# Graph transformer layer: two attention stages, gated MLP and routed experts

A Trainium2 kernel in raw Bass, and a series of changes to it. Each change is traced through the code, then its result is given.

The kernel runs one layer over 384 tokens of width 1024, with a separate instruction stream for each engine and semaphore counts kept by `Tally`, which `repeat` carries through `Fori` loops. Weights arrive as quarters of [128, 1024] in a ring of slots in `raw`; the scalar engine writes the float32r part into `wsp[:, 0, slot, :]` and raises `w_hi`, and the vector engine writes the remainder into `wsp[:, 1, slot, :]` and raises `w_lo`. The tensor engine waits for `w_lo` in `open_quarter`, runs three passes over high and low parts, and raises `w_started` on the first matmul of a quarter, which `prep` uses to decide when a slot may be refilled. The down projection keeps three quarters in use for all three token tiles and signals `down_ready` after each tile. The expert stage takes ten slots of 128 rows through `rowbuf`, `h_buf` and `y_buf`, storing each slot to `ys_dram` and counting stores in `y_out`.

## The inputs

The reference program's inputs, by name, type and shape:

~~~text
x: float32 [384, 1024]
src: int32 [6144]
dst: int32 [6144]
edge_type_5: int32 [6144]
L0_gnn_edge_type_weights: float32 [4]
L0_gnn_wq: float32 [1024, 1024]
L0_gnn_bq: float32 [1024]
L0_gnn_wk: float32 [1024, 1024]
L0_gnn_bk: float32 [1024]
L0_gnn_wv: float32 [1024, 1024]
L0_gnn_bv: float32 [1024]
L0_gnn_wiq: float32 [1024, 1024]
L0_gnn_biq: float32 [1024]
L0_gnn_wik: float32 [1024, 1024]
L0_gnn_bik: float32 [1024]
L0_gnn_wiv: float32 [1024, 1024]
L0_gnn_biv: float32 [1024]
L0_gnn_wo: float32 [1024, 1024]
L0_gnn_bo: float32 [1024]
L0_mix_Wqkv: float32 [1024, 3072]
L0_mix_bqkv: float32 [3072]
L0_mix_Wg: float32 [1024, 341]
L0_mix_bg: float32 [341]
L0_mix_Wu: float32 [1024, 341]
L0_mix_bu: float32 [341]
L0_mix_Wd: float32 [341, 1024]
L0_mix_bd: float32 [1024]
L0_mix_g1: float32 [1024]
L0_mix_b1: float32 [1024]
L0_mix_g2: float32 [1024]
L0_mix_b2: float32 [1024]
L0_ffn_switch_w: float32 [1024, 8]
L0_ffn_switch_b: float32 [8]
L0_ffn_w1: float32 [8, 1024, 512]
L0_ffn_b1: float32 [8, 512]
L0_ffn_w2: float32 [8, 512, 1024]
L0_ffn_b2: float32 [8, 1024]
~~~

## The kernel

This version passes the check below. Parts that the changes do not touch are left out, as marked.

~~~python
from contextlib import ExitStack, contextmanager
import concourse.bass as bass
from concourse import mybir
ALU = mybir.AluOpType
ACT = mybir.ActivationFunctionType
F32 = mybir.dt.float32
F32R = mybir.dt.float32r
I32 = mybir.dt.int32
AX_X = mybir.AxisListType.X
P = 128
N = 384
NT = N // P
D = 1024
KT = D // P
HEADS = 16
PAIRS = HEADS // 2
DH = D // HEADS
E_EDGES = 6144
EC = E_EDGES // P
GROUP = 3
PIECES = EC // GROUP
FH = 341
FHT = 3
EXPERTS = 8
F = 512
SLOTS = (N - EXPERTS) // P + EXPERTS
RING = 4
HALF = 512
NONE = -1.0e30
PASSES = ((0, 0), (0, 1), (1, 0))
B_MQ, B_MK, B_Q, B_K, B_V, B_IQ, B_IK, B_IV, B_G, B_U = 0, 8, 16, 24, 32, 40, 48, 56, 64, 67
NBIAS = 70
C_ID, C_TRI, C_ONE, C_W8, C_SLOT, C_EXP = 0, 128, 256, 384, 392, 392 + SLOTS * EXPERTS
C_SPARE = C_EXP + 1
NCONST = C_SPARE + EC
R_LOGIT, R_MAX, R_NMAX, R_EXP, R_SUM, R_PROB, R_HOT, R_FIRST, R_RANK, R_TOTAL, R_POS = range(11)
Q_MQ, Q_MK, Q_MV, Q_GQ, Q_GK, Q_GV, Q_GU = 0, 8, 16, 24, 32, 40, 48
Q_DOWN = Q_GU + 2 * FHT
Q_PAIR = Q_DOWN + 3
Q_WO = Q_PAIR + 3 * PAIRS
Q_MOE = Q_WO + 8
QE = 8
class Tally:
    def __init__(self, n=0):
        self.n, self.i, self.per = n, None, 0
    @property
    def value(self):
        return self.n if self.i is None else self.i * self.per + self.n
    def add(self, n=1):
        self.n += n
        return self.value
@contextmanager
def repeat(engine, times, per):
    first = {t: t.n for t in per}
    with engine.Fori(0, times) as i:
        for t, n in per.items():
            t.i, t.per = i, n
        yield i
    for t, n in per.items():
        assert t.n == first[t] + n, (t.n, first[t], n)
        t.n, t.i = first[t] + n * times, None
def slot_of(q):
    if q < Q_PAIR:
        return q % RING
    if q < Q_WO:
        return 1 + (q - Q_PAIR) % 3
    return (q - Q_WO) % RING
def graph_layer(nc, x, rowb, cols, consts, later, src_rows, dst_rows, src_cols, dst_cols, type_cols,
                type_weights, w_stream, w_experts, switch_w, b12, out):
    with ExitStack() as ctx:
        def sb(name, shape, dt=F32):
            return ctx.enter_context(nc.sbuf_tensor(name, shape, dt))
        def sem(name):
            return ctx.enter_context(nc.semaphore(name))
# ... lines 75 to 86 left out
        vt = sb("vt", [P, N])
        diag = sb("diag", [P, P])
        rowbuf = sb("rowbuf", [P, 2, D])
        bias = sb("bias", [P, NBIAS])
        cst = sb("cst", [P, NCONST])
        swt = sb("swt", [P, KT, EXPERTS])
        sbias = sb("sbias", [P, NT * EXPERTS])
        ones_r = sb("ones_r", [P, 2], F32R)
        slot_hot = sb("slot_hot", [P, P], F32R)
        ei = sb("ei", [P, 3, EC], I32)
        ef = sb("ef", [P, 6, EC])
        eidx = sb("eidx", [P, EC], I32)
        tw = sb("tw", [P, 4, 4])
        dup = sb("dup", [P, EC])
        stats = sb("stats", [P, NT, 2, 6])
        mv = sb("mv", [P, NT, 2])
        rs = sb("rs", [P, NT, 2])
        half = sb("half", [P, 1])
        den = sb("den", [P, 2 * NT])
        smx = sb("smx", [P, 2, NT])
        snm = sb("snm", [P, 2, NT])
        ssum = sb("ssum", [P, 2, NT])
        sinv = sb("sinv", [P, 2, NT])
        rt = sb("rt", [P, 11, NT * EXPERTS])
        cum = sb("cum", [P, 4, 12])
        slotc = sb("slotc", [P, SLOTS, EXPERTS])
        slote = sb("slote", [P, 3, SLOTS])
        posi = sb("posi", [P, NT], I32)
        rowi = sb("rowi", [P, SLOTS], I32)
        ident = cst[:, C_ID:C_ID + P]
        tri = cst[:, C_TRI:C_TRI + P]
        ones = cst[:, C_ONE:C_ONE + P]
        maskflat = maskb[:].rearrange("p t n -> p (t n)")
        probs = work[:].rearrange("p (s t n) -> p s t n", s=2, t=NT)
        edge_rows = [rowbuf[:].rearrange("p a b -> p (a b)")[:, 768 * n:768 * (n + 1)].bitcast(I32)
                     .rearrange("p (a b) -> p a b", a=2) for n in range(2)]
        codes = work[:, 0:N]
# ... lines 124 to 129 left out
        ps = ctx.enter_context(nc.psum_tensor("ps", [P, 8, HALF], F32))
        table = nc.dram_tensor("edge_table", [N * N + P * EC, 1], F32).ap()
        xs_dram = nc.dram_tensor("slot_x", [SLOTS * P, D], F32).ap()
        ys_dram = nc.dram_tensor("slot_y", [SLOTS * P, D], F32).ap()
# ... lines 134 to 150 left out
        hid_hi, hid_lo = sem("hid_hi"), sem("hid_lo")
        down_ready, down_sum, mix_done = sem("down_ready"), sem("down_sum"), sem("mix_done")
        s_ready, s_max, s_exp, s_norm = sem("s_ready"), sem("s_max"), sem("s_exp"), sem("s_norm")
        pt_ready, pt_hi, pt_lo = sem("pt_ready"), sem("pt_hi"), sem("pt_lo")
# ... lines 155 to 177 left out
        def set_banks(t):
            return ps[:, 2 + 2 * t:4 + 2 * t, :].rearrange("p a (b c) -> p (a b) c", c=P)
        def whole(a):
            return ps[:, a:a + 2, :].rearrange("p a b -> p (a b)")
# ... lines 182 to 187 left out
            def load(row, slot, split):
                if split is not None:
                    sp.wait_ge(w_lo, split)
                sp.dma_start(raw[:, slot, :], w_stream[bass.ds(row, P), :]).then_inc(raw_in[slot], 16)
            def load_piece(first, buf, read):
                for k, r in enumerate((src_rows, dst_rows)):
                    if read is not None:
                        sp.wait_ge(piece_done, read)
                    sp.dma_start(edge_rows[buf][:, k, :],
                                 r[bass.ds(first, N)].partition_broadcast(P)).then_inc(piece_in[buf], 16)
# ... lines 198 to 221 left out
            def expert_rows(s, first):
                r = sp.value_load(rowi[0:1, bass.ds(s, 1)], min_val=0, max_val=(EXPERTS - 1) * QE * P)
                return [sp.snap(r + (first + j) * P) for j in range(4)]
            def load_expert(row, j, split):
                sp.wait_ge(w_lo, split)
                sp.dma_start(raw[:, j, :], w_experts[bass.ds(row, P), :]).then_inc(raw_in[j], 16)
# ... lines 228 to 241 left out
        def _(pool):
            step, rows_in = Tally(), Tally()
            R_BV, R_G1, R_B1, R_BD, R_G2, R_B2, R_BO, R_SW = range(8)
            def then(ins):
                ins.then_inc(pool_step, 1)
                pool.wait_ge(pool_step, step.add())
            def load_row(k, buf):
                pool.dma_start(rowbuf[:, buf, :], rowb[k].partition_broadcast(P)).then_inc(rowb_in, 16)
                rows_in.add(16)
# ... lines 251 to 256 left out
            def rstd(t, n):
                pool.wait_ge(stats_done, n + 1)
                then(nc.gpsimd.tensor_scalar(rs[:, t, 0:1], mv[:, t, 1:2], 1e-5, None, ALU.add))
                nc.gpsimd.tensor_tensor(rs[:, t, 1:2], rs[:, t, 0:1], half[:], ALU.pow).then_inc(rstd_done, 1)
# ... lines 261 to 306 left out
            for s in range(SLOTS):
                pool.dma_start(xs_dram[s * P:(s + 1) * P, :], rowbuf[:, 0, :]).then_inc(zero_out, 16)
            pool.wait_ge(zero_out, 16 * SLOTS)
            load_row(R_G2, 0)
            load_row(R_B2, 1)
# ... lines 312 to 330 left out
            for t in range(NT):
                rstd(t, 3 * NT + t)
            pool.wait_ge(zero_out, 16 * SLOTS)
            pool.wait_ge(pos_done, 1)
            for t in range(NT):
                pool.wait_ge(x2_done, t + 1)
                src = rowbuf[:, t, :] if t < 2 else work[:, 0:D]
                pool.indirect_dma_start(
                    out=xs_dram, out_offset=bass.IndirectOffsetOnAxis(ap=posi[:, t:t + 1], axis=0),
                    in_=src, in_offset=None).then_inc(xs_out, 16)
            pool.wait_ge(y_out, 16 * SLOTS)
            for t in range(NT):
                dst = rowbuf[:, t, :] if t < 2 else work[:, 0:D]
# ... lines 344 to 347 left out
        def _(act):
# ... lines 349 to 352 left out
            def prep(slot):
                act.wait_ge(raw_in[slot], used[slot].add(16))
                if q_no.i is not None or q_no.n >= RING:
                    act.wait_ge(w_started, q_no.value - 1)
                nc.scalar.activation(wsp[:, 0, slot, :], raw[:, slot, :], ACT.Copy).then_inc(w_hi, 1)
                q_no.add()
            def acc_part(dst, rows, b):
                bank = acc.n % 2
                act.wait_ge(acc_ready, acc.add())
                nc.scalar.activation(dst, ps[rows, bank, 0:N], ACT.Identity, bias=b).then_inc(acc_hi, 1)
# ... lines 363 to 373 left out
            def elu_step(m, j):
                bank = acc.n % 2
                if acc.i is not None or acc.n:
                    act.wait_ge(acc_free, acc.value)
                act.wait_ge(acc_ready, acc.add())
                b = bias[:, bass.ds(m + B_MQ, 1)]
                nc.scalar.activation(elu_e, ps[:, bank, 0:N], ACT.Exp, bias=b).then_inc(elu_parts, 1)
                nc.scalar.activation(elu_r, ps[:, bank, 0:N], ACT.Relu, bias=b).then_inc(elu_parts, 1)
                prep((j + 2) % RING)
                act.wait_ge(acc_free, acc.value)
                return acc.n
            def elu_hi_part(big, m):
                nc.scalar.activation(feat[big][:, 0, bass.ds(m, 1), :], elu_s, ACT.Copy).then_inc(elu_hi, 1)
            for j in range(RING):
                elu_step(j, j)
                elu_hi_part(1, j)
            with repeat(act, 1, turn) as i:
                for j in range(RING):
                    elu_step(i * RING + (RING + j), j)
                    elu_hi_part(1, i * RING + (RING + j))
            with repeat(act, 2, turn) as i:
                for j in range(RING):
                    elu_step(i * RING + (2 * RING + j), j)
# ... lines 397 to 408 left out
            for n, b0 in enumerate((B_Q, B_K, B_V)):
                with repeat(act, 2, turn) as i:
                    for j in range(RING):
                        m = i * RING + j
                        acc_part(feat[1 + n][:, 0, bass.ds(m, 1), :], everyone, bias[:, bass.ds(m + b0, 1)])
                        prep((j + 2) % RING)
            for t in range(NT):
                act.wait_ge(tr_ready, NT + t + 1)
                nc.scalar.activation(feat[0][:, 0, :, t * P:(t + 1) * P], set_banks(t), ACT.Copy).then_inc(tr_hi, 1)
            for m in range(FHT):
                bank = acc.n % 2
                act.wait_ge(acc_free, acc.value)
                act.wait_ge(acc_ready, acc.add())
                nc.scalar.activation(gate, ps[:, bank, 0:N], ACT.Silu, bias=bias[:, B_G + m:B_G + m + 1])\
                    .then_inc(acc_free, 1)
                prep(slot_of(q_no.n))
                act.wait_ge(acc_free, acc.add())
                nc.scalar.activation(pt[:, 0, m, :], hid, ACT.Copy).then_inc(hid_hi, 1)
                prep(slot_of(q_no.n))
            prep(slot_of(q_no.n))
            prep(slot_of(q_no.n))
            act.wait_ge(down_ready, NT)
            prep(slot_of(q_no.n))
            exp_no, pt_no = Tally(), Tally()
            def exps(s):
                act.wait_ge(s_max, exp_no.add())
                for t in range(NT):
                    nc.scalar.activation(probs[:, s, t, :], probs[:, s, t, :], ACT.Exp,
                                         bias=snm[:, s, t:t + 1], scale=DH ** -0.5,
                                         accum_out=ssum[:, s, t:t + 1]).then_inc(s_exp, 1)
            def pt_part(s):
                act.wait_ge(pt_ready, pt_no.add())
                nc.scalar.activation(pt[:, 0, :, :], ps[:, 2 + 3 * s:5 + 3 * s, 0:N], ACT.Copy).then_inc(pt_hi, 1)
            def head_rows(s):
                return slice(s * DH, (s + 1) * DH)
            def pair(p, first, last):
                if not first:
                    exps(0)
                    exps(1)
                acc_part(qp[:, 0, :], everyone, bias[:, bass.ds(p + B_IQ, 1)])
                prep(3)
                if not first:
                    pt_part(0)
                acc_part(kp[:, 0, :], everyone, bias[:, bass.ds(p + B_IK, 1)])
                prep(0 if last else 1)
                if not first:
                    acc_part(feat[0][head_rows(0), 0, bass.ds(p - 1, 1), :], head_rows(0), 0.0)
                    pt_part(1)
                acc.add()
                prep(1 if last else 2)
                if not first:
                    acc_part(feat[0][head_rows(1), 0, bass.ds(p - 1, 1), :], head_rows(1), 0.0)
                bank = acc.n % 2
                act.wait_ge(acc_ready, acc.add())
                nc.scalar.activation(vp[:, 0, :, :], ps[:, bank, 0:N].rearrange("p (t d) -> p t d", t=NT),
                                     ACT.Copy).then_inc(acc_hi, 1)
            pair(0, True, False)
            with repeat(act, PAIRS - 2, {q_no: 3, acc: 6, exp_no: 2, pt_no: 2,
                                         used[1]: 16, used[2]: 16, used[3]: 16}) as i:
                pair(i + 1, False, False)
            pair(PAIRS - 1, False, True)
            exps(0)
            exps(1)
# ... lines 472 to 474 left out
            for q in range(Q_WO + 2, Q_MOE):
                prep(slot_of(q))
            act.wait_ge(b12_in, 16)
            nc.scalar.activation(bigs[3][0:EXPERTS, 0, 0:F + D], work[0:EXPERTS, 0:F + D], ACT.Copy)\
# ... lines 479 to 491 left out
            nc.scalar.activation(pt[0:EXPERTS, 0, 0, :], ps[0:EXPERTS, 1, 0:N], ACT.Copy).then_inc(hott_copied, 1)
            xt, h_no, y_no, ht = Tally(2 * NT), Tally(), Tally(), Tally()
            act.wait_ge(xs_out, 16 * NT)
            act.dma_start(rowbuf[:, 0, :], xs_dram[0:P, :]).then_inc(xs_in, 16)
            def split_slot():
                act.wait_ge(tr_ready, xt.add())
                nc.scalar.activation(bigs[1][:, 0, 0:D], whole(2), ACT.Copy).then_inc(tr_hi, 1)
            def prep_x(slot):
                act.wait_ge(raw_in[slot], used[slot].add(16))
                act.wait_ge(w_started, q_no.value - 2)
                nc.scalar.activation(wsp[:, 0, slot, :], raw[:, slot, :], ACT.Copy).then_inc(w_hi, 1)
                q_no.add()
            def gelu():
                act.wait_ge(h_ready, h_no.add())
                nc.scalar.activation(h_buf, ps[:, 0, :], ACT.Gelu_apprx_tanh).then_inc(h_act, 1)
            def split_hidden():
                act.wait_ge(ht_ready, ht.add())
                nc.scalar.activation(bigs[2][:, 0, 0:F], ps[:, 1, :], ACT.Copy).then_inc(ht_hi, 1)
            def first_half_of_y(i):
                act.wait_ge(y_ready, y_no.add())
                act.wait_ge(y_out, i * 16)
                nc.scalar.activation(y_buf[:, 0:HALF], ps[:, 4, :], ACT.Copy).then_inc(y_half0, 1)
            def store_y(i):
                row = act.snap(i * P)
                act.wait_ge(y_half0, y_no.value)
                act.wait_ge(y_half1, y_no.value)
                act.dma_start(ys_dram[bass.ds(row, P), :], y_buf).then_inc(y_out, 16)
            prep_x(0)
            prep_x(1)
            split_slot()
            act.dma_start(rowbuf[:, 0, :], xs_dram[P:2 * P, :]).then_inc(xs_in, 16)
            for j in (2, 3, 0, 1):
                prep_x(j)
            gelu()
            split_slot()
            split_hidden()
            def slot_turn(i, last):
                if not last:
                    row = act.snap(i * P + 2 * P)
                    act.dma_start(rowbuf[:, 0, :], xs_dram[bass.ds(row, P), :]).then_inc(xs_in, 16)
                for j in (2, 3, 0, 1):
                    prep_x(j)
                gelu()
                if not last:
                    split_slot()
                for j in (2, 3, 0, 1):
                    prep_x(j)
                first_half_of_y(i)
                split_hidden()
                store_y(i)
            with repeat(act, SLOTS - 2, {q_no: QE, xt: 1, h_no: 1, y_no: 1, ht: 1,
                                         **{u: 32 for u in used}}) as i:
                slot_turn(i, False)
            slot_turn(SLOTS - 2, True)
            prep_x(2)
            prep_x(3)
            first_half_of_y(SLOTS - 1)
            store_y(SLOTS - 1)
        @block.vector
        def _(dve):
            q_no, step = Tally(), Tally()
            acc, hi_no = Tally(), Tally()
            everyone = slice(0, P)
            def then(ins):
                ins.then_inc(dve_step, 1)
                dve.wait_ge(dve_step, step.add())
            def lo(dst, value, hi):
                return nc.vector.tensor_tensor(dst, value, hi.bitcast(F32), ALU.subtract)
            def prep(slot):
                dve.wait_ge(w_hi, q_no.add())
                lo(wsp[:, 1, slot, :], raw[:, slot, :], wsp[:, 0, slot, :]).then_inc(w_lo, 1)
            def acc_part(dst, hi, rows, b):
                bank = acc.n % 2
                acc.add()
                dve.wait_ge(acc_hi, hi_no.add())
                nc.vector.scalar_tensor_tensor(out=dst, in0=ps[rows, bank, 0:N], scalar=b, in1=hi.bitcast(F32),
                                               op0=ALU.add, op1=ALU.subtract).then_inc(acc_free, 1)
            def statistics(t):
                for c in range(2):
                    ins = nc.vector.bn_stats(stats[:, t, c, :], tok[:, t, c * HALF:(c + 1) * HALF])
                then(ins)
                nc.vector.bn_aggr(mv[:, t, :], stats[:, t, :, :].rearrange("p a b -> p (a b)"))\
                    .then_inc(stats_done, 1)
            turn = {q_no: RING, acc: RING, hi_no: RING}
            nc.vector.memset(ones_r[:].bitcast(F32), 1.0).then_inc(ones_set, 1)
            for t in range(NT):
# ... lines 578 to 672 left out
            for n, b0 in enumerate((B_Q, B_K, B_V)):
                with repeat(dve, 2, turn) as i:
                    for j in range(RING):
                        m = i * RING + j
# ... lines 677 to 683 left out
            for m in range(FHT):
                prep(slot_of(q_no.n))
                acc.add()
                bank = acc.n % 2
                dve.wait_ge(acc_free, acc.value)
                if m:
                    dve.wait_ge(hid_lo, m)
                dve.wait_ge(acc_ready, acc.add())
                nc.vector.scalar_tensor_tensor(out=hid, in0=ps[:, bank, 0:N], scalar=bias[:, B_U + m:B_U + m + 1],
                                               in1=gate, op0=ALU.add, op1=ALU.mult).then_inc(acc_free, 1)
                prep(slot_of(q_no.n))
                dve.wait_ge(hid_hi, m + 1)
                lo(pt[:, 1, m, :], hid, pt[:, 0, m, :]).then_inc(hid_lo, 1)
            for _ in range(3):
                prep(slot_of(q_no.n))
            for t in range(NT):
                dve.wait_ge(bd_added, t + 1)
                dve.wait_ge(down_ready, t + 1)
                nc.vector.tensor_tensor(tok[:, t, :], tok[:, t, :], whole(2 + 2 * t), ALU.add).then_inc(down_sum, 1)
                dve.wait_ge(down_sum, t + 1)
                statistics(t)
            s_no, exp_no, norm_no, pt_no = Tally(), Tally(), Tally(), Tally()
            def maxima(s):
                dve.wait_ge(s_ready, s_no.add())
                for t in range(NT):
                    ins = nc.vector.tensor_tensor_reduce(
                        out=probs[:, s, t, :], in0=ps[:, 2 + 3 * s + t, 0:N], in1=maskb[:, t, :], scale=1.0,
                        scalar=3.0 * NONE, op0=ALU.add, op1=ALU.max, accum_out=smx[:, s, t:t + 1])
                then(ins)
                nc.vector.tensor_scalar(snm[:, s, :], smx[:, s, :], -DH ** -0.5, None, ALU.mult).then_inc(s_max, 1)
            def normalise(s):
                dve.wait_ge(s_exp, exp_no.add(NT))
                then(nc.vector.reciprocal(sinv[:, s, :], ssum[:, s, :]))
                for t in range(NT):
                    ins = nc.vector.tensor_scalar(probs[:, s, t, :], probs[:, s, t, :], sinv[:, s, t:t + 1],
                                                  None, ALU.mult)
                ins.then_inc(s_norm, 1)
            def pt_part(s):
                dve.wait_ge(pt_hi, pt_no.add())
                lo(pt[:, 1, :, :], ps[:, 2 + 3 * s:5 + 3 * s, 0:N], pt[:, 0, :, :]).then_inc(pt_lo, 1)
            def head_rows(s):
                return slice(s * DH, (s + 1) * DH)
            def out_part(s, p):
                f = feat[0][head_rows(s), :, bass.ds(p, 1), :]
                acc_part(f[:, 1, :, :], f[:, 0, :, :], head_rows(s), 0.0)
            def pair(p, first, last):
                if not first:
                    normalise(0)
                acc_part(qp[:, 1, :], qp[:, 0, :], everyone, bias[:, bass.ds(p + B_IQ, 1)])
                prep(3)
                if not first:
                    normalise(1)
                    pt_part(0)
                acc_part(kp[:, 1, :], kp[:, 0, :], everyone, bias[:, bass.ds(p + B_IK, 1)])
                prep(0 if last else 1)
                if not first:
                    out_part(0, p - 1)
                    pt_part(1)
                bank = acc.n % 2
                dve.wait_ge(acc_ready, acc.add())
                nc.vector.tensor_scalar(vt[:], ps[:, bank, 0:N], bias[:, bass.ds(p + B_IV, 1)], None, ALU.add)\
                    .then_inc(acc_free, 1)
                prep(1 if last else 2)
                if not first:
                    out_part(1, p - 1)
                acc_part(vp[:, 1, :, :].rearrange("p t d -> p (t d)"), vp[:, 0, :, :].rearrange("p t d -> p (t d)"),
# ... lines 750 to 752 left out
            dve.wait_ge(mask_in, 16)
            pair(0, True, False)
            with repeat(dve, PAIRS - 2, {q_no: 3, acc: 6, hi_no: 5, s_no: 2, exp_no: 2 * NT, pt_no: 2,
                                         step: 4}) as i:
                pair(i + 1, False, False)
            pair(PAIRS - 1, False, True)
            normalise(0)
            normalise(1)
# ... lines 761 to 785 left out
            def tile3(k):
                return rt[:, k, :].rearrange("p (t e) -> p t e", t=NT)
            def spread(a):
                return a.unsqueeze(2).to_broadcast([P, NT, EXPERTS])
# ... lines 790 to 816 left out
            cmp = slotc[:]
            slots = cst[:, C_SLOT:C_SLOT + SLOTS * EXPERTS].rearrange("p (s e) -> p s e", s=SLOTS)
            then(nc.vector.tensor_tensor(cmp, end.unsqueeze(1).to_broadcast([P, SLOTS, EXPERTS]), slots, ALU.is_le))
            then(nc.vector.reduce_sum(slote[:, 0, :], cmp, AX_X))
            then(nc.vector.tensor_scalar(slote[:, 1, :], slote[:, 0, :], float(EXPERTS - 1), None, ALU.min))
            then(nc.vector.tensor_scalar(slote[:, 2, :], slote[:, 1, :], cst[:, C_EXP:C_EXP + 1], None, ALU.is_equal))
            nc.vector.tensor_scalar(rowi[:], slote[:, 1, :], float(QE * P), None, ALU.mult).then_inc(route_done, 1)
            first = rt[:, R_FIRST, 0:EXPERTS]
            then(nc.vector.tensor_tensor(first, end, nblk, ALU.subtract))
# ... lines 826 to 833 left out
            then(nc.vector.reciprocal(rt[:, R_PROB, 0:NT], rt[:, R_SUM, 0:NT]))
            for t in range(NT):
                dve.wait_ge(b2_ready, t + 1)
                nc.vector.scalar_tensor_tensor(out=tok[:, t, :], in0=whole(4), scalar=rt[:, R_PROB, t:t + 1],
                                               in1=tok[:, t, :], op0=ALU.mult, op1=ALU.add).then_inc(b2_added, 1)
            xt, y_no, ht, slot_no = Tally(2 * NT), Tally(), Tally(), Tally()
            def hot_slot(s):
                nc.vector.tensor_copy(slot_hot[0:EXPERTS, :],
                                      slote[0:EXPERTS, 2, bass.ds(s, 1)].to_broadcast([EXPERTS, P]))\
                    .then_inc(slot_set, 1)
            def split_slot():
                dve.wait_ge(tr_hi, xt.add())
                lo(bigs[1][:, 1, 0:D], whole(2), bigs[1][:, 0, 0:D]).then_inc(tr_free, 1)
            def split_hidden():
                dve.wait_ge(ht_hi, ht.add())
                lo(bigs[2][:, 1, 0:F], ps[:, 1, :], bigs[2][:, 0, 0:F]).then_inc(ht_lo, 1)
            def second_half_of_y(i):
                dve.wait_ge(y_ready, y_no.add())
                dve.wait_ge(y_out, i * 16)
                nc.vector.tensor_copy(y_buf[:, HALF:D], ps[:, 5, :]).then_inc(y_half1, 1)
            prep(0)
            prep(1)
            split_slot()
            hot_slot(0)
            for j in (2, 3, 0, 1):
                prep(j)
            split_slot()
            hot_slot(1)
            split_hidden()
            def slot_turn(i, last):
                for j in (2, 3, 0, 1):
                    prep(j)
                if not last:
                    split_slot()
                    hot_slot(i + 2)
                for j in (2, 3, 0, 1):
                    prep(j)
                second_half_of_y(i)
                split_hidden()
            with repeat(dve, SLOTS - 2, {q_no: QE, xt: 1, y_no: 1, ht: 1}) as i:
                slot_turn(i, False)
            slot_turn(SLOTS - 2, True)
            prep(2)
            prep(3)
            second_half_of_y(SLOTS - 1)
            dve.wait_ge(b2_added, NT)
            for t in range(NT):
                src = rowbuf[:, t, :] if t < 2 else work[:, 0:D]
                dve.wait_ge(yg_in[t], 16)
                nc.vector.scalar_tensor_tensor(out=tok[:, t, :], in0=src, scalar=rt[:, R_PROB, t:t + 1],
                                               in1=tok[:, t, :], op0=ALU.mult, op1=ALU.add).then_inc(sum_done, 1)
        @block.tensor
        def _(pe):
            q_no, acc = Tally(), Tally()
            def open_quarter():
                pe.wait_ge(w_lo, q_no.add())
            def open_acc():
                bank = acc.n % 2
                if acc.i is not None or acc.n >= 2:
                    pe.wait_ge(acc_free, acc.value - 1)
                acc.add()
                return bank
            def feature_major(slot, moving):
                open_quarter()
                bank = open_acc()
                for k in range(KT):
                    for n, (a, b) in enumerate(PASSES):
                        ins = nc.tensor.matmul(ps[:, bank, 0:N], wsp[:, a, slot, k * P:(k + 1) * P],
                                               moving[:, b, k, :], start=(k == 0 and n == 0),
                                               stop=(k == KT - 1 and n == 2))
                        if k == 0 and n == 0:
                            ins.then_inc(w_started, 1)
                ins.then_inc(acc_ready, 1)
            def token_major(slot, j, stationary, banks, ready):
                open_quarter()
                for t in range(NT):
                    for kk in range(2):
                        k = 2 * j + kk
                        for n, (a, b) in enumerate(PASSES):
                            ins = nc.tensor.matmul(ps[:, banks + t, :], stationary[:, b, k, t * P:(t + 1) * P],
                                                   wsp[:, a, slot, kk * HALF:(kk + 1) * HALF],
                                                   start=(k == 0 and n == 0), stop=(k == KT - 1 and n == 2))
                            if t == 0 and kk == 0 and n == 0:
                                ins.then_inc(w_started, 1)
                    if j == 3:
                        ins.then_inc(ready, 1)
            turn = {q_no: RING, acc: RING}
            pe.wait_ge(const_in, 32)
            for t in range(NT):
# ... lines 923 to 937 left out
            for mt in range(NT):
                bank = open_acc()
                for k in range(KT):
                    for n, (a, b) in enumerate(PASSES):
                        ins = nc.tensor.matmul(ps[:, bank, 0:N], feat[2][:, a, k, mt * P:(mt + 1) * P],
                                               feat[1][:, b, k, :], start=(k == 0 and n == 0),
                                               stop=(k == KT - 1 and n == 2))
                ins.then_inc(acc_ready, 1)
            pe.wait_ge(acc_free, acc.value)
            pe.wait_ge(tm_lo, 2 * NT)
            pe.wait_ge(ones_set, 1)
            for t in range(NT):
# ... lines 950 to 952 left out
                for mt in range(NT):
                    for a in range(2):
                        nc.tensor.matmul(ps[:, b0 + 2, 0:2], pt[:, a, mt, t * P:(t + 1) * P], ones_r[:],
                                         start=(mt == 0 and a == 0), stop=(mt == NT - 1 and a == 1))
                for h in range(2):
                    for mt in range(NT):
                        for n, (a, b) in enumerate(PASSES):
                            ins = nc.tensor.matmul(ps[:, b0 + h, :], pt[:, a, mt, t * P:(t + 1) * P],
                                                   tokv[3][:, b, mt, h * HALF:(h + 1) * HALF],
                                                   start=(mt == 0 and n == 0), stop=(mt == NT - 1 and n == 2))
                ins.then_inc(num_ready, 1)
            for _ in range(3):
                with repeat(pe, 2, turn):
                    for j in range(RING):
                        feature_major(j, feat[0])
            pe.wait_ge(num_free, NT)
            for t in range(NT):
                pe.wait_ge(x1_done, t + 1)
                for k in range(KT):
                    ins = nc.tensor.transpose(set_banks(t)[:, k, :], tok[:, t, k * P:(k + 1) * P], ident)
                ins.then_inc(tr_ready, 1)
            pe.wait_ge(tr_free, 2 * NT)
            for q in range(Q_GU, Q_DOWN):
                feature_major(slot_of(q), feat[0])
            pe.wait_ge(hid_lo, FHT)
            for t in range(NT):
                for h in range(2):
                    for k in range(FHT):
                        blk = h * FHT + k
                        slot, kk = slot_of(Q_DOWN + blk // 2), blk % 2
                        if t == 0 and kk == 0:
                            open_quarter()
                        for n, (a, b) in enumerate(PASSES):
                            ins = nc.tensor.matmul(ps[:, 2 + 2 * t + h, :], pt[:, b, k, t * P:(t + 1) * P],
                                                   wsp[:, a, slot, kk * HALF:(kk + 1) * HALF],
                                                   start=(k == 0 and n == 0), stop=(k == FHT - 1 and n == 2))
                            if t == 0 and n == 0 and kk == 0:
                                ins.then_inc(w_started, 1)
                ins.then_inc(down_ready, 1)
            pt_no, norm_no, s_no = Tally(), Tally(), Tally()
            def transpose_probs(s):
                pe.wait_ge(s_norm, norm_no.add())
                for mt in range(NT):
                    for t in range(NT):
                        ins = nc.tensor.transpose(ps[:, 2 + 3 * s + mt, t * P:(t + 1) * P],
                                                  probs[:, s, t, mt * P:(mt + 1) * P], ident)
                ins.then_inc(pt_ready, 1)
            def attend(s):
                pe.wait_ge(pt_lo, pt_no.add())
                bank = open_acc()
                for mt in range(NT):
                    for n, (a, b) in enumerate(PASSES):
                        ins = nc.tensor.matmul(ps[:, bank, 0:N], vp[:, a, mt, :], pt[:, b, mt, :],
                                               start=(mt == 0 and n == 0), stop=(mt == NT - 1 and n == 2))
                ins.then_inc(acc_ready, 1)
            def scores(s):
                rows = slice(s * DH, (s + 1) * DH)
                for t in range(NT):
                    for n, (a, b) in enumerate(PASSES):
                        ins = nc.tensor.matmul(ps[:, 2 + 3 * s + t, 0:N], qp[rows, a, t * P:(t + 1) * P],
                                               kp[rows, b, :], start=(n == 0), stop=(n == 2))
                ins.then_inc(s_ready, 1)
            def pair(first, last):
                feature_major(1, feat[1])
                if not first:
                    transpose_probs(0)
                feature_major(2, feat[2])
                if not first:
                    attend(0)
                    transpose_probs(1)
                feature_major(3, feat[3])
                if not first:
                    attend(1)
                pe.wait_ge(acc_free, acc.value if first else acc.value - 1)
                bank = open_acc()
                for mt in range(NT):
# ... lines 1029 to 1032 left out
            pe.wait_ge(down_sum, NT)
            pair(True, False)
            with repeat(pe, PAIRS - 2, {q_no: 3, acc: 6, norm_no: 2, pt_no: 2}):
                pair(False, False)
            pair(False, True)
# ... lines 1038 to 1088 left out
            def load_tokens():
                pe.wait_ge(xs_in, xs_no.add(16))
                for k in range(KT):
                    ins = nc.tensor.transpose(whole(2)[:, k * P:(k + 1) * P], rowbuf[:, 0, k * P:(k + 1) * P], ident)
                ins.then_inc(tr_ready, 1)
            def up(first):
                pe.wait_ge(tr_free, xt.add())
                if not first:
                    pe.wait_ge(h_act, h_act_no.add())
# ... lines 1098 to 1112 left out
            def down(first):
                pe.wait_ge(ht_lo, ht_no.add())
                if not first:
                    pe.wait_ge(y_half0, y_no.add())
                    pe.wait_ge(y_half1, y_no.value)
                for j in range(4):
                    open_quarter()
# ... lines 1120 to 1129 left out
            def transpose_hidden():
                pe.wait_ge(h_act, h_act_no.value + 1)
                for k in range(F // P):
                    ins = nc.tensor.transpose(ps[:, 1, k * P:(k + 1) * P], h_buf[:, k * P:(k + 1) * P], ident)
                ins.then_inc(ht_ready, 1)
# ... lines 1135 to 1137 left out
            transpose_hidden()
            def slot_turn(first, last):
                up(False)
                if not last:
                    load_tokens()
                down(first)
                transpose_hidden()
# ... lines 1145 to 1149 left out
def _feature_quarters(w):
    k, n = w.shape
    return w.reshape(k // 128, 128, n // 128, 128).transpose(2, 1, 0, 3).reshape(-1, 1024)
def _token_quarters(w):
    k, n = w.shape
    return w.reshape(k // 256, 2, 128, n // 512, 512).transpose(3, 0, 2, 1, 4).reshape(-1, 1024)
def kernel(**inputs):
# ... lines 1157 to 1185 left out
    row8[0:NT * EXPERTS] = _np.tile(ff("switch_b"), NT)
    rowb = _np.stack([bq[2 * D:], mx("g1"), mx("b1"), mx("bd"), mx("g2"), mx("b2"), g("bo"), row8])
    r = _np.arange(P)
    consts = _np.concatenate([
        _np.eye(P), (r[:, None] < r[None, :]).astype(f32), _np.ones((P, P)),
        _np.tile(_np.arange(EXPERTS, 0, -1), (P, 1)),
        _np.tile(_np.repeat(_np.arange(SLOTS), EXPERTS), (P, 1)), r[:, None],
# ... lines 1193 to 1205 left out
    aps = [nc.dram_tensor("in_" + k, v.shape, _mybir.dt.from_np(v.dtype), kind="ExternalInput").ap()
           for k, v in arrays.items()]
    out = nc.dram_tensor("out_dram", (N, D), _mybir.dt.float32, kind="ExternalOutput").ap()
# ... lines 1209 to 1212 left out
~~~

## The check

Each version is built for the chip and then run in the instruction-level simulator with its race detector on. The run must end, and the outputs must be finite and agree with the reference within bounds. A version can fail by a data race (a PSUM bank conflict among them), a semaphore race, a deadlock, NaN or inf, wrong values, a read of memory that it has not written, or a refusal by the build. The simulator fills memory that was never written with NaN and refuses most reads of bytes that still belong to an earlier tile.

## Change 1, to the kernel above

This one passes the check and is taken as given; a later change starts from it.

~~~diff
--- before.py
+++ after.py
@@ -102,6 +102,7 @@
         mv = sb("mv", [P, NT, 2])
         rs = sb("rs", [P, NT, 2])
         half = sb("half", [P, 1])
+        waited = sb("waited", [P, 1])
         den = sb("den", [P, 2 * NT])
         smx = sb("smx", [P, 2, NT])
         snm = sb("snm", [P, 2, NT])
@@ -705,6 +706,7 @@
             s_no, exp_no, norm_no, pt_no = Tally(), Tally(), Tally(), Tally()
             def maxima(s):
                 dve.wait_ge(s_ready, s_no.add())
+                nc.vector.memset(waited[:], 0.0)
                 for t in range(NT):
                     ins = nc.vector.tensor_tensor_reduce(
                         out=probs[:, s, t, :], in0=ps[:, 2 + 3 * s + t, 0:N], in1=maskb[:, t, :], scale=1.0,
@@ -870,8 +872,9 @@
                     prep(j)
                 second_half_of_y(i)
                 split_hidden()
-            with repeat(dve, SLOTS - 2, {q_no: QE, xt: 1, y_no: 1, ht: 1}) as i:
-                slot_turn(i, False)
+            slot_turn(0, False)
+            with repeat(dve, SLOTS - 3, {q_no: QE, xt: 1, y_no: 1, ht: 1}) as i:
+                slot_turn(i + 1, False)
             slot_turn(SLOTS - 2, True)
             prep(2)
             prep(3)
~~~

## Change 2, on top of change 1

~~~diff
--- before.py
+++ after.py
@@ -528,7 +528,7 @@
             split_hidden()
             def slot_turn(i, last):
                 if not last:
-                    row = act.snap(i * P + 2 * P)
+                    row = i * P + 2 * P if isinstance(i, int) else act.snap(i * P + 2 * P)
                     act.dma_start(rowbuf[:, 0, :], xs_dram[bass.ds(row, P), :]).then_inc(xs_in, 16)
                 for j in (2, 3, 0, 1):
                     prep_x(j)
@@ -540,9 +540,10 @@
                 first_half_of_y(i)
                 split_hidden()
                 store_y(i)
-            with repeat(act, SLOTS - 2, {q_no: QE, xt: 1, h_no: 1, y_no: 1, ht: 1,
+            slot_turn(0, False)
+            with repeat(act, SLOTS - 3, {q_no: QE, xt: 1, h_no: 1, y_no: 1, ht: 1,
                                          **{u: 32 for u in used}}) as i:
-                slot_turn(i, False)
+                slot_turn(i + 1, False)
             slot_turn(SLOTS - 2, True)
             prep_x(2)
             prep_x(3)
@@ -706,7 +707,6 @@
             s_no, exp_no, norm_no, pt_no = Tally(), Tally(), Tally(), Tally()
             def maxima(s):
                 dve.wait_ge(s_ready, s_no.add())
-                nc.vector.memset(waited[:], 0.0)
                 for t in range(NT):
                     ins = nc.vector.tensor_tensor_reduce(
                         out=probs[:, s, t, :], in0=ps[:, 2 + 3 * s + t, 0:N], in1=maskb[:, t, :], scale=1.0,
@@ -851,7 +851,8 @@
                 lo(bigs[2][:, 1, 0:F], ps[:, 1, :], bigs[2][:, 0, 0:F]).then_inc(ht_lo, 1)
             def second_half_of_y(i):
                 dve.wait_ge(y_ready, y_no.add())
-                dve.wait_ge(y_out, i * 16)
+                if not isinstance(i, int) or i:
+                    dve.wait_ge(y_out, i * 16)
                 nc.vector.tensor_copy(y_buf[:, HALF:D], ps[:, 5, :]).then_inc(y_half1, 1)
             prep(0)
             prep(1)
@@ -872,9 +873,8 @@
                     prep(j)
                 second_half_of_y(i)
                 split_hidden()
-            slot_turn(0, False)
-            with repeat(dve, SLOTS - 3, {q_no: QE, xt: 1, y_no: 1, ht: 1}) as i:
-                slot_turn(i + 1, False)
+            with repeat(dve, SLOTS - 2, {q_no: QE, xt: 1, y_no: 1, ht: 1}) as i:
+                slot_turn(i, False)
             slot_turn(SLOTS - 2, True)
             prep(2)
             prep(3)
~~~

The scalar engine's first `slot_turn` moves out of its loop, the vector engine's returns into its own, the `waited` memset goes, and `second_half_of_y` skips its `y_out` wait for a literal zero. Two things are to be checked: whether the peeled turn and loop load and store every slot's rows once, with unchanged semaphore counts, and whether `y_buf[:, HALF:D]` is rewritten only after its preceding store has finished.

On the scalar engine the prologue loads rows of slots 0 and 1. `slot_turn(0, False)` loads from row 256, slot 2, and seven trips with `i + 1` load slots 3 to 9; `slot_turn(SLOTS - 2, True)` loads nothing. Stores go 0, then 1 to 7, then 8 and 9. `store_y` hands `act.snap` a literal for slot 0, as it already did for 8 and 9. The peeled turn advances `q_no` by 8, each `used` by 32 and the other tallies by 1, and the loop multiplies the same amounts by 7, making the former eight turns. The load into `rowbuf` still follows the prologue's second `split_slot`, which waited for `tr_ready` 8. Every slot is handled once with equal counts.

`second_half_of_y` now receives a `Fori` index for eight trips, then the literals 8 and 9. The index is no `int`, so the waits are 0, 16 to 112, 128 and 144, and the skipping branch is never taken. Store i is issued only after `y_half0` and `y_half1` reach i + 1, which the two halves raise after waiting for `y_out` at 16 × i, so at most one store is in flight and `y_out` at 16 × i means all earlier stores finished.

Verdict: it passes the check.

Result: the version passed the check.

## Change 3, to the kernel above

~~~diff
--- before.py
+++ after.py
@@ -425,10 +425,8 @@
                 act.wait_ge(acc_free, acc.add())
                 nc.scalar.activation(pt[:, 0, m, :], hid, ACT.Copy).then_inc(hid_hi, 1)
                 prep(slot_of(q_no.n))
-            prep(slot_of(q_no.n))
-            prep(slot_of(q_no.n))
-            act.wait_ge(down_ready, NT)
-            prep(slot_of(q_no.n))
+            for _ in range(3):
+                prep(slot_of(q_no.n))
             exp_no, pt_no = Tally(), Tally()
             def exps(s):
                 act.wait_ge(s_max, exp_no.add())
~~~

The scalar engine no longer waits for `down_ready` to reach `NT` before the last of the three `prep` calls ahead of the attention pairs. Two things are to be checked: whether the `w_started` wait in `prep` keeps `wsp[:, 0, slot, :]` intact until every token tile's down matmuls have read it, and whether the vector engine's `prep`, ordered by `w_hi`, leaves `wsp[:, 1, slot, :]` intact equally long.

The first `prep(3)` of the scalar engine's `pair` is quarter 59, so the three calls before it are quarters 56, 57 and 58, in slots 0, 1 and 2. Slot 2 also holds quarter 54, `Q_DOWN`, whose blocks 0 and 1 every token tile reads at `h` = 0. For quarter 58 `prep` waits for `w_started` at 58 − 1 = 57. The tensor engine raises it under `if t == 0 and n == 0 and kk == 0`, so 57 arrives at block 4 of tile 0, while tiles 1 and 2 have yet to read slot 2. The scalar engine may then overwrite `wsp[:, 0, 2, :]` with quarter 58 while those matmuls read it: nothing orders the write behind them.

The vector engine's third `prep` waits for `w_hi` at 59, which that same write raises, and carries no more than `w_started` at 57. Its write to `wsp[:, 1, 2, :]` is likewise unordered against pass `(1, 0)` of tiles 1 and 2. This second fault comes after the first, because it waits for the scalar write to complete. The version has a data race on `wsp`.

Verdict: it fails with a data race.

Result: the version failed with a data race.

~~~text
RaceCondition: Single-core race (core 0)
WRITE(wsp) without proper synchronization with prior op READ(wsp) which is PE instruction #1460, but this WRITE is only synchronized with PE instructions through #1453.
Prior Instruction I-4383 :  PE Matmult out=[dt.float32@ps_set+2048:[[4096, 128], [1, 512]]] in=[dt.float32r@wsp_set+2048:[[8192, 128], [1, 512]], dt.float32r@pt_set+1280:[[2304, 128], [1, 128]]] start_tensor_calc=False stop_tensor_calc=False tile_size=(128, 128) tile_position=(0, 0) 
Current Instruction I-1448 : ACT Activation wait:S[w_started]>=57 out=[dt.float32r@wsp_set+2048:[[8192, 128], [1, 1024]]] in=[dt.float32@raw_set+2048:[[4096, 128], [1, 1024]], 0, 1, 0] func=ActivationFunctionType.Copy  update:S[w_hi]++1
~~~

## Change 4, to the kernel above

~~~diff
--- before.py
+++ after.py
@@ -425,10 +425,8 @@
                 act.wait_ge(acc_free, acc.add())
                 nc.scalar.activation(pt[:, 0, m, :], hid, ACT.Copy).then_inc(hid_hi, 1)
                 prep(slot_of(q_no.n))
-            prep(slot_of(q_no.n))
-            prep(slot_of(q_no.n))
-            act.wait_ge(down_ready, NT)
-            prep(slot_of(q_no.n))
+            for _ in range(3):
+                prep(slot_of(q_no.n))
             exp_no, pt_no = Tally(), Tally()
             def exps(s):
                 act.wait_ge(s_max, exp_no.add())
@@ -980,8 +978,6 @@
                     for k in range(FHT):
                         blk = h * FHT + k
                         slot, kk = slot_of(Q_DOWN + blk // 2), blk % 2
-                        if t == 0 and kk == 0:
-                            open_quarter()
                         for n, (a, b) in enumerate(PASSES):
                             ins = nc.tensor.matmul(ps[:, 2 + 2 * t + h, :], pt[:, b, k, t * P:(t + 1) * P],
                                                    wsp[:, a, slot, kk * HALF:(kk + 1) * HALF],
~~~

The scalar engine drops its `down_ready` wait before the last of three `prep` calls, and the tensor engine drops `open_quarter` from the down projection. Two things are to be checked: whether the down matmuls and every later quarter still wait for a `w_lo` count that covers their own `wsp` slot, and whether `prep` refills a slot only after all token tiles have read it.

The last `w_lo` wait before the down matmuls is now that of quarter 53, for 54; `pe.wait_ge(hid_lo, FHT)` follows. Down reads quarters 54, 55 and 56 in slots 2, 3 and 0. On the vector engine the preps of 54 and 55 stand ahead of the third `hid_lo` increment, but 56 is the first of `for _ in range(3)`, behind it. The scalar engine's `prep` of 56 waits for `w_started` at 55, which the first down matmul raises. From there the tensor engine runs on to block 4 and reads slot 0 with no wait. Its read of `wsp[:, 0, 0, :]`, where quarter 52 still lies, and the scalar engine's write of quarter 56 are unordered. That is a data race.

Later quarters are also uncovered: `q_no` stays three short, so quarter 59 waits for `w_lo` at 57, not 60. As for refilling, `prep` of 58 waits for no tensor-engine count beyond `w_started` at 57, raised in tile 0, while tiles 1 and 2 still read slot 2. The scalar engine reaches quarter 56 before 57 and 58, so slot 0 is met first.

Verdict: it fails with a data race.

Result: the version failed with a data race.

~~~text
RaceCondition: Single-core race (core 0)
WRITE(wsp) without proper synchronization with prior op READ(wsp) which is PE instruction #1454, but this WRITE is only synchronized with PE instructions through #1441.
Prior Instruction I-4374 :  PE Matmult out=[dt.float32@ps_set+1536:[[4096, 128], [1, 512]]] in=[dt.float32r@wsp_set:[[8192, 128], [1, 512]], dt.float32r@pt_set+1536:[[2304, 128], [1, 128]]] start_tensor_calc=False stop_tensor_calc=False tile_size=(128, 128) tile_position=(0, 0) 
Current Instruction I-1442 : ACT Activation wait:S[w_started]>=55 out=[dt.float32r@wsp_set:[[8192, 128], [1, 1024]]] in=[dt.float32@raw_set:[[4096, 128], [1, 1024]], 0, 1, 0] func=ActivationFunctionType.Copy  update:S[w_hi]++1
~~~
